# Output recombination moved onto PSUM halves with the FFN folded into the accumulators, a TensorE turn for the last weights, and re-timed statistics and early work

A Trainium2 kernel in Tile, reviewed for correctness before it was run.

## The reference

~~~python
import numpy as np
import jax
import jax.numpy as jnp
def _softmax(x, axis=-1):
    return jax.nn.softmax(x, axis=axis)
def _gelu(x):
    return jax.nn.gelu(x, approximate=True)
def _silu(x):
    return jax.nn.silu(x)
def _sigmoid(x):
    return jax.nn.sigmoid(x)
def _layernorm(x, axis=-1, eps=1e-05):
    m = jnp.mean(x, axis=axis, keepdims=True)
    v = jnp.var(x, axis=axis, keepdims=True)
    return (x - m) / jnp.sqrt(v + eps)
def _scatter_add(tgt, idx, src, axis=0):
    return tgt.at[idx].add(src)
def _segment_sum(src, seg, n):
    return jax.ops.segment_sum(src, seg, n)
kernel_name = 'mk_prb_d1_jaxref_r8_0d6f52'
def setup_inputs(seed: int=0):
    np.random.seed(seed)
    _w = jnp.asarray
    def _L0_attn_setup():
        import jax, jax.numpy as jnp
        import numpy as np
        DIM_IN, DIM_K, DIM_V, N_QUERY = (128, 128, 128, 8)
        def _kaiming_uniform(key, shape):
            fan_in = shape[-2] if len(shape) > 1 else shape[-1]
            gain = 1.0 / np.sqrt(3.0)
            bound = gain * np.sqrt(3.0 / fan_in)
            return jax.random.uniform(key, shape, jnp.float32, -bound, bound)
        key = jax.random.key(seed)
        kx, kq, kk, kv, ko = jax.random.split(key, 5)
        x = jax.random.normal(kx, (4, 256, DIM_IN), dtype=jnp.float32)
        proj_q = _kaiming_uniform(kq, (N_QUERY, DIM_IN, DIM_K))
        proj_k = _kaiming_uniform(kk, (DIM_IN, DIM_K))
        proj_v = _kaiming_uniform(kv, (DIM_IN, DIM_V))
        proj_o = _kaiming_uniform(ko, (N_QUERY, DIM_IN, DIM_V))
        return {'x': x, 'proj_q': proj_q, 'proj_k': proj_k, 'proj_v': proj_v, 'proj_o': proj_o}
    _L0_attn_in = _L0_attn_setup()
    def _L0_ffn_setup():
        import jax, jax.numpy as jnp
        import numpy as np
        A, M, H = (4, 128, 128)
        E, N = (8, 512)
        key = jax.random.key(seed)
        kx, k1, k2 = jax.random.split(key, 3)
        x = jax.random.normal(kx, (A, M, H), dtype=jnp.float32)
        w1 = jax.random.normal(k1, (E, H, N), dtype=jnp.float32) * 0.02
        w2 = jax.random.normal(k2, (E, N, H), dtype=jnp.float32) * 0.02
        return {'x': x, 'w1': w1, 'w2': w2}
    _L0_ffn_in = _L0_ffn_setup()
    _d = {'L0_attn_x': _L0_attn_in['x'], 'L0_attn_proj_q': _L0_attn_in['proj_q'], 'L0_attn_proj_k': _L0_attn_in['proj_k'], 'L0_attn_proj_v': _L0_attn_in['proj_v'], 'L0_attn_proj_o': _L0_attn_in['proj_o'], 'L0_ffn_w1': _L0_ffn_in['w1'], 'L0_ffn_w2': _L0_ffn_in['w2']}
    _x0 = _d['L0_attn_x']
    _d['L0_attn_x'] = jax.random.normal(jax.random.fold_in(jax.random.key(seed), 1), (8, 1024, 128), dtype=_x0.dtype)
    del _x0
    return _d
def reference(L0_attn_x, L0_attn_proj_q, L0_attn_proj_k, L0_attn_proj_v, L0_attn_proj_o, L0_ffn_w1, L0_ffn_w2):
    def _L0_attn_ref(x, proj_q, proj_k, proj_v, proj_o):
        import jax, jax.numpy as jnp
        import numpy as np
        DIM_IN, DIM_K, DIM_V, N_QUERY = (128, 128, 128, 8)
        def _kaiming_uniform(key, shape):
            fan_in = shape[-2] if len(shape) > 1 else shape[-1]
            gain = 1.0 / np.sqrt(3.0)
            bound = gain * np.sqrt(3.0 / fan_in)
            return jax.random.uniform(key, shape, jnp.float32, -bound, bound)
        Q = jnp.einsum('bnd,hdk->bhnk', x, proj_q)
        K = jnp.einsum('bmd,dk->bmk', x, proj_k)
        V = jnp.einsum('bmd,dv->bmv', x, proj_v)
        logits = jnp.einsum('bhnk,bmk->bhnm', Q, K)
        weights = jax.nn.softmax(logits, axis=-1)
        O = jnp.einsum('bhnm,bmv->bhnv', weights, V)
        Y = jnp.einsum('bhnv,hdv->bnd', O, proj_o)
        return Y
    def _L0_ffn_ref(x, w1, w2):
        import jax, jax.numpy as jnp
        import numpy as np
        A, M, H = (4, 128, 128)
        E, N = (8, 512)
        mid = jnp.einsum('amh,ehn->aemn', x, w1)
        out = jnp.einsum('aemn,enh->amh', mid, w2)
        return out
    x = L0_attn_x
    xn = _layernorm(x, axis=-1)
    x = x + _L0_attn_ref(xn, L0_attn_proj_q, L0_attn_proj_k, L0_attn_proj_v, L0_attn_proj_o) + _L0_ffn_ref(xn, L0_ffn_w1, L0_ffn_w2)
    return x
_drawn_inputs = setup_inputs
def setup_inputs(seed=0):
    import zlib
    import numpy as np
    out = dict(_drawn_inputs(seed))
    spreads = {}
    factors = {}
    for name, (base, spread) in spreads.items():
        noise = np.random.default_rng([zlib.crc32(name.encode()), seed]).standard_normal(out[name].shape)
        drawn = base * np.exp(spread * noise) if base else spread * noise
        out[name] = jnp.asarray(drawn.astype(out[name].dtype))
    for name, factor in factors.items():
        out[name] = (out[name] * factor).astype(out[name].dtype)
    return out
~~~

## The kernel before

This version passed the check below.

~~~python
from contextlib import ExitStack
import concourse.bass as bass
import concourse.tile as tile
from concourse import mybir
from concourse.bass import ts
from concourse.masks import make_identity
from concourse._compat import with_exitstack
F32 = mybir.dt.float32
AF = mybir.ActivationFunctionType
ALU = mybir.AluOpType
AX = mybir.AxisListType
PSUM = bass.MemoryType.PSUM
@with_exitstack
def kernel_body(
    ctx: ExitStack,
    tc: tile.TileContext,
    x: bass.AP,
    proj_q: bass.AP,
    proj_k: bass.AP,
    proj_v: bass.AP,
    proj_o: bass.AP,
    w1: bass.AP,
    w2: bass.AP,
    out: bass.AP,
):
    nc = tc.nc
    ctx.enter_context(tc.manual_schedule())
    P = 128
    HP = P // 2
    EPS = 1e-5
    B, S, D = x.shape
    H = proj_q.shape[0]
    NE, _, NF = w1.shape
    NB = S // P
    GN = 4
    GS = GN * P
    NFC = NF // P
    Q = 32
    NQ = P // Q
    HC = NB // 2
    assert D == P and S == 2 * GS and NB == 2 * GN and NF == GS and H == 2 * GN
    assert NE * NFC == 32 and B >= 2
    NS = B * H * NB
    LAG = 12
    const = ctx.enter_context(tc.tile_pool(name="const", bufs=1))
    batch = ctx.enter_context(tc.tile_pool(name="batch", bufs=2))
    work = ctx.enter_context(tc.tile_pool(name="work", bufs=2))
    small = ctx.enter_context(tc.tile_pool(name="small", bufs=4))
    ps_sc = ctx.enter_context(tc.tile_pool(name="ps_sc", bufs=2, space=PSUM))
    ps_acc = ctx.enter_context(tc.tile_pool(name="ps_acc", bufs=1, space=PSUM))
    def blocks(t):
        return t.rearrange("p (c d) -> p c d", d=P)
    def slot(name):
        return ps_sc.tile([P, S], F32, tag="sc", name=name)
    banks = [0]
    def bank(name):
        banks[0] = (banks[0] + 1) % 3
        return ps_acc.tile([P, GS], F32, tag=f"acc{banks[0]}", name=name)
    xs, xns, xnTs, qTs, vfs = {}, {}, {}, {}, {}
    def load_x(b, parts, queue):
        xs[b] = batch.tile([P, NB, D], F32, tag="x", name=f"x_{b}")
        rows = x[b].rearrange("(c p) d -> p c d", p=P)
        n = NB // parts
        for i in range(parts):
            queue.dma_start(xs[b][:, ts(i, n), :], rows[:, ts(i, n), :])
    def scratch(tag, size, pool=work, bufs=None):
        return pool.tile([P, size], F32, tag=tag, name=f"scratch_{tag}", bufs=bufs)
    TURNED = NQ * NB * Q * GN
    VF = GN * 7 * HC * HP
    s_q = scratch("turned", TURNED)
    wk, wq = s_q[:, :P], blocks(s_q[:, P : P + H * P])
    wkT = s_q[:, (H + 1) * P : (H + 2) * P]
    wqT = blocks(s_q[:, (H + 2) * P : (2 * H + 2) * P])
    wkqT = blocks(s_q[:, (H + 1) * P : (H + 3) * P])
    s_v = scratch("vf", VF, batch)
    wv, wo = s_v[:, :P], blocks(s_v[:, P : P + H * P])
    wvT = s_v[:, (H + 1) * P : (H + 2) * P]
    woT = blocks(s_v[:, (H + 2) * P : (2 * H + 2) * P])
    w1T = blocks(s_v[:, (2 * H + 2) * P : (2 * H + 2 + NE * NFC) * P])
    w1s = blocks(scratch("g1", TURNED, bufs=1))
    w2s = blocks(scratch("g0", TURNED))
    nc.scalar.dma_start(wk, proj_k)
    nc.scalar.dma_start(wq[:, :1], proj_q[:1].rearrange("h d k -> d h k"))
    load_x(0, 2, nc.sync)
    nc.scalar.dma_start(wq[:, 1:], proj_q[1:].rearrange("h d k -> d h k"))
    nc.sync.dma_start(wv, proj_v)
    nc.sync.dma_start(
        w1s.rearrange("p (e c) x -> p e (c x)", e=NE), w1.rearrange("e h n -> h e n")
    )
    nc.sync.dma_start(wo, proj_o.rearrange("h d v -> d h v"))
    nc.sync.dma_start(
        w2s.rearrange("p (e c) h -> p e c h", e=NE), w2.rearrange("e (c p) h -> p e c h", p=P)
    )
    ident = const.tile([P, P], F32, tag="ident", name="ident")
    make_identity(nc, ident)
    eps = const.tile([P, 1], F32, tag="eps", name="eps")
    nc.gpsimd.memset(eps, EPS)
    warm = const.tile([P, 2], F32, tag="warm", name="warm")
    nc.scalar.activation(warm[:, 0:1], eps, AF.Sqrt)
    sel = const.tile([P, 3, P], F32, tag="sel", name="sel")
    nc.gpsimd.memset(sel, 0.0)
    lo, hi = slice(0, HP), slice(HP, P)
    for k, rows, cols in (
        (0, lo, lo),
        (0, hi, lo),
        (0, hi, hi),
        (1, lo, hi),
        (1, hi, hi),
        (2, lo, hi),
        (2, hi, lo),
    ):
        nc.gpsimd.tensor_copy(sel[rows, k, cols], ident[rows, rows])
    wqk = const.tile([P, H, P], F32, tag="wqk", name="wqk")
    wvo = const.tile([P, H, P], F32, tag="wvo", name="wvo")
    wf = const.tile([P, P], F32, tag="wf", name="wf")
    moments = const.tile([P, B, NB, 2], F32, tag="moments", name="moments")
    rstd = const.tile([P, B, NB], F32, tag="rstd", name="rstd")
    def transposed(dst, srcs, name, copy):
        pt = blocks(bank(name))
        for c, src in enumerate(srcs):
            nc.tensor.transpose(pt[:, c, :], src, ident)
        copy(dst, pt[:, : len(srcs), :])
    def wqk_product(first, n):
        pt = blocks(bank(f"pwqk_{first}"))
        for c in range(n):
            nc.tensor.matmul(
                pt[:, c, :], lhsT=wqT[:, first + c, :], rhs=wkT, start=True, stop=True
            )
        nc.scalar.copy(wqk[:, first : first + n, :], pt[:, :n, :])
    def wvo_product(g):
        pt = bank(f"pwvo_{g}")
        nc.tensor.matmul(pt, lhsT=wvT, rhs=woT[:, ts(g, GN), :], start=True, stop=True)
        nc.scalar.copy(wvo[:, ts(g, GN), :], blocks(pt))
    pwf = []
    def ffn_weights(k):
        if k == 0:
            pwf.append(ps_acc.tile([P, GS], F32, tag="acc3", name="pwf"))
        n = NE * NFC
        for i in range(8 * k, 8 * k + 8):
            nc.tensor.matmul(
                pwf[0][:, :P],
                lhsT=w1T[:, i, :],
                rhs=w2s[:, i, :],
                start=(i == 0),
                stop=(i == n - 1),
            )
        if k == 3:
            nc.scalar.copy(wf, pwf.pop()[:, :P])
    def row_stats(src, b, chunks):
        st = small.tile([P, len(chunks), 6], F32, tag="st", name=f"st_{b}_{chunks[0]}")
        for i, c in enumerate(chunks):
            nc.vector.bn_stats(st[:, i, :], src[:, c, :])
            nc.vector.bn_aggr(moments[:, b, c, :], st[:, i, :])
    def row_scale(b0, b1, c0=0, c1=NB):
        r = rstd[:, b0:b1, c0:c1]
        nc.scalar.activation(r, moments[:, b0:b1, c0:c1, 1], AF.Sqrt, bias=eps)
        nc.vector.reciprocal(r, r)
    def normalize(b, engine, chunks):
        if b not in xns:
            xns[b] = batch.tile([P, NB, D], F32, tag="xn", name=f"xn_{b}")
        for c in chunks:
            engine.tensor_scalar(
                xns[b][:, c, :],
                xs[b][:, c, :],
                moments[:, b, c, 0:1],
                rstd[:, b, c : c + 1],
                ALU.subtract,
                ALU.mult,
            )
    def xn_t(b, g=None):
        if b not in xnTs:
            xnTs[b] = batch.tile([P, S], F32, tag="xnT", name=f"xnT_{b}")
        if g is None:
            pt, first, n = slot(f"pxn_{b}"), 0, NB
        else:
            pt, first, n = bank(f"pxn_{b}_{g}"), g * GN, GN
        for c in range(n):
            nc.tensor.transpose(pt[:, ts(c, P)], xns[b][:, first + c, :], ident)
        nc.scalar.copy(xnTs[b][:, first * P : (first + n) * P], pt)
    def both_halves(dst, lhsT, rhs):
        for half in range(2):
            r = ts(half, HP)
            nc.tensor.matmul(dst[r], lhsT=lhsT[:, r], rhs=rhs, start=True, stop=True)
    def queries(u, g=None, copy=nc.scalar.copy):
        b, h = divmod(u, H)
        if u not in qTs:
            qTs[u] = work.tile([P, S], F32, tag="qT", name=f"qT_{u}")
        if g is None:
            pq, cols = slot(f"pq_{u}"), (0, 1)
        else:
            pq, cols = bank(f"pq_{u}_{g}"), (g,)
        for k, c in enumerate(cols):
            both_halves(pq[:, ts(k, GS)], wqk[:, h, :], xnTs[b][:, ts(c, GS)])
        copy(qTs[u][:, cols[0] * GS : (cols[-1] + 1) * GS], pq)
    def values(s, c):
        b, k = divmod(s, 2)
        if c == 0:
            vfs[s] = batch.tile([P, GN, 7, HC, HP], F32, tag="vf", name=f"vf_{s}")
        vf = vfs[s]
        if s == 0:
            pv = [bank(f"pv_{s}_{c}_{g}") for g in range(2)]
        else:
            both = slot(f"pv_{s}_{c}")
            pv = [both[:, ts(g, GS)] for g in range(2)]
        for g in range(2):
            both_halves(pv[g], xnTs[b][:, ts(c + g * HC, P)], wvo[:, ts(k, GN), :])
        v1, v2 = (t.rearrange("p (h j x) -> p h j x", h=GN, j=2) for t in pv)
        b11, b12, b21, b22 = v1[:, :, 0], v1[:, :, 1], v2[:, :, 0], v2[:, :, 1]
        t1, t2, t3, t4 = vf[:, :, 4, c], vf[:, :, 5, c], vf[:, :, 6, c], vf[:, :, 3, c]
        nc.scalar.copy(vf[:, :, 0, c], b11)
        nc.scalar.copy(vf[:, :, 1:3, c], v2)
        nc.vector.tensor_sub(t1, b12, vf[:, :, 0, c])
        nc.vector.tensor_sub(t3, vf[:, :, 2, c], b12)
        nc.vector.tensor_sub(t2, b22, t1)
        nc.vector.tensor_sub(t4, b21, t2)
    sums, es, turned, g0s, g1s, f1s, f4s = {}, {}, {}, {}, {}, {}, {}
    def logits(i):
        u, n = divmod(i, NB)
        pl = slot(f"pl_{i}")
        for g in range(2):
            both_halves(
                pl[:, ts(g, GS)], qTs[u][:, ts(n, P)], xnTs[u // H][:, ts(g, GS)]
            )
        nmax = small.tile([P, 1], F32, tag="nmax", name=f"nmax_{i}")
        nc.vector.reduce_max(nmax, pl, AX.X, negate=True)
        sums[i] = small.tile([P, 1], F32, tag="sums", name=f"sums_{i}")
        es[i] = work.tile([P, S], F32, tag="e", name=f"e_{i}")
        nc.scalar.activation(es[i], pl, AF.Exp, bias=nmax, accum_out=sums[i])
    def divide(i):
        rinv = small.tile([P, 1], F32, tag="rinv", name=f"rinv_{i}")
        nc.vector.reciprocal(rinv, sums.pop(i))
        nc.scalar.mul(es[i], es[i], rinv)
    def weights_t(i):
        k, j = divmod(i, GN)
        if j == 0:
            turned[k] = work.tile([P, NQ, NB, GN, Q], F32, tag="turned", name=f"turned_{k}")
        nc.vector.transpose(
            turned[k].rearrange("p k c t q -> p c k t q")[:, :, :, j, :],
            es.pop(i).rearrange("p (c k q) -> p c k q", k=NQ, q=Q),
        )
        if j == GN - 1:
            move_blocks(k)
    def move_blocks(k):
        src = turned.pop(k)
        u, g = divmod(k, 2)
        dst = work.tile(
            [P, NQ, NB, GN, Q], F32, tag=f"g{g}", name=f"g{g}_{u}", bufs=2 - g
        )
        (g1s if g else g0s)[u] = dst
        for r in range(NQ):
            for d in range(NQ):
                nc.sync.dma_start(dst[ts(d, Q), r], src[ts(r, Q), d])
    def key_half(t, a):
        return t[:, :, ts(a, HC)].rearrange("p r c t q -> p r c (t q)")
    def form(name, u):
        return work.tile([P, NQ, HC, GN * Q], F32, tag="f", name=f"{name}_{u}")
    def sum_early(u):
        f1s[u] = form("f1", u)
        nc.gpsimd.tensor_add(f1s[u], key_half(g0s[u], 0), key_half(g0s[u], 1))
    def sums_late(u, engine):
        x1, x2 = key_half(g0s[u], 0), key_half(g0s[u], 1)
        y1, y2 = key_half(g1s[u], 0), key_half(g1s[u], 1)
        engine.tensor_sub(x1, y1, x1)
        engine.tensor_sub(x2, f1s[u], y1)
        f4s[u] = form("f4", u)
        engine.tensor_sub(f4s[u], y2, x2)
    accs = {}
    def pair(u, j):
        b, h = divmod(u, H)
        if h == 0 and j == 0:
            accs[b] = [
                ps_acc.tile([P, GS], F32, tag=f"acc{k}", name=f"acc{k}_{b}") for k in range(4)
            ]
        vf = vfs[u // GN]
        x1, x2 = key_half(g0s[u], 0), key_half(g0s[u], 1)
        if j < 2:
            acc, first, last = 3, 0, 1
            halves = ((x2, 3, j), (x2, 3, j + 2))
        else:
            acc, c = divmod(j - 2, HC)
            first, last = acc * HC + 2, acc * HC + 5
            if acc == 0:
                halves = ((key_half(g1s[u], 1), 1, c), (key_half(g1s[u], 0), 0, c))
            elif acc == 1:
                halves = ((f1s[u], 4, c), (x1, 6, c))
            else:
                halves = ((f4s[u], 2, c), (x2, 5, c))
        for half, (w, f, c) in enumerate(halves):
            nc.tensor.matmul(
                accs[b][acc][ts(half, HP)],
                lhsT=vf[:, u % GN, f, c, :],
                rhs=w[:, :, c, :],
                start=(h == 0 and j == first),
                stop=(h == H - 1 and j == last),
            )
    ends = {}
    def in_order(t):
        return t.rearrange("p (r t q) -> p t r q", r=NQ, q=Q)
    def by_query(t):
        return t.rearrange("p (t r q) -> p t r q", t=GN, q=Q)
    def collect(b, k):
        acc = in_order(accs[b][k])
        if k == 3:
            two = [batch.tile([P, 2, GS], F32, tag="xn", name=f"end{n}_{b}") for n in range(2)]
            ends[b] = [t[:, n] for t in two for n in range(2)]
        e, g, j, m = (by_query(t) for t in ends[b])
        if k == 3:
            nc.scalar.copy(j[lo], acc[lo])
            nc.scalar.copy(m[hi], acc[hi])
        elif k == 0:
            nc.scalar.copy(e, acc)
        elif k == 1:
            nc.scalar.copy(m[lo], acc[lo])
            nc.vector.tensor_add(j[hi], acc[hi], e[hi])
        else:
            nc.scalar.copy(g[hi], acc[hi])
            nc.vector.tensor_add(g[lo], acc[lo], m[lo])
            nc.vector.tensor_add(j[hi], acc[hi], j[hi])
            del accs[b]
    def rows_out(b):
        po = slot(f"po_{b}")
        e, g, j, m = ends.pop(b)
        for c in range(NB):
            terms = ((j, 0), (m, 2)) if c < GN else ((e, 0), (g, 1))
            nc.tensor.matmul(
                po[:, ts(c, P)], lhsT=xnTs[b][:, ts(c, P)], rhs=wf, start=True, stop=False
            )
            for n, (t, k) in enumerate(terms):
                nc.tensor.matmul(
                    po[:, ts(c, P)],
                    lhsT=t[:, ts(c % GN, P)],
                    rhs=sel[:, k, :],
                    start=False,
                    stop=(n == 1),
                )
        nc.vector.tensor_add(xs[b], blocks(po), xs[b])
    def store(b):
        nc.sync.dma_start(out[b].rearrange("(c p) d -> p c d", p=P), xs.pop(b))
    def one(t):
        return t.rearrange("p (c x) -> p c x", c=1)
    def w1_part(k):
        copy = nc.vector.tensor_copy if k % 2 else nc.scalar.copy
        transposed(w1T[:, ts(k, GN)], [w1s[:, GN * k + c] for c in range(GN)], f"pw1_{k}", copy)
    def wq_part(first, last):
        transposed(
            wqT[:, first:last], [wq[:, h] for h in range(first, last)], f"pwq_{first}", nc.scalar.copy
        )
    def wo_part(g):
        heads = range(g * GN, (g + 1) * GN)
        transposed(woT[:, ts(g, GN)], [wo[:, h] for h in heads], f"pwo_{g}", nc.scalar.copy)
    CA, CB = range(GN), range(GN, NB)
    transposed(wkqT, [wk, wq[:, 0]], "pwk", nc.scalar.copy)
    row_stats(xs[0], 0, CA)
    row_scale(0, 1, 0, GN)
    wqk_product(0, 1)
    normalize(0, nc.vector, CA)
    xn_t(0, 0)
    row_stats(xs[0], 0, CB)
    row_scale(0, 1, GN, NB)
    nc.scalar.activation(warm[:, 1:2], eps, AF.Exp)
    normalize(0, nc.vector, CB)
    queries(0, 0, nc.vector.tensor_copy)
    xn_t(0, 1)
    early = {
        0: [lambda: queries(0, 1), lambda: wq_part(1, 5), lambda: wq_part(5, 8)],
        1: [lambda: wqk_product(1, 4), lambda: wqk_product(5, 3)],
        2: [lambda: queries(1, 0), lambda: w1_part(0), lambda: w1_part(1)],
        3: [lambda: queries(1, 1), lambda: w1_part(2), lambda: w1_part(3)],
        4: [
            lambda: w1_part(4),
            lambda: w1_part(5),
            lambda: transposed(one(wvT), [wv], "pwv", nc.scalar.copy),
            lambda: ffn_weights(0),
        ],
        5: [lambda: w1_part(6), lambda: w1_part(7), lambda: ffn_weights(1)],
        6: [lambda: wo_part(0), lambda: wo_part(1), lambda: ffn_weights(2)],
        7: [lambda: wvo_product(0), lambda: wvo_product(1), lambda: ffn_weights(3)],
        8: [lambda: values(0, 0)],
        9: [lambda: values(0, 1)],
        10: [lambda: values(0, 2)],
        11: [lambda: values(0, 3)],
    }
    PAIRS = (2, 2, 1, 2)
    stat_rows = {}
    stat_order = [(b, c) for b in range(2, B) for c in range(0, NB, 2)]
    def stat_load(b):
        stat_rows[b] = batch.tile([P, NB, D], F32, tag="xn", name=f"xstat_{b}")
        nc.scalar.dma_start(stat_rows[b], x[b].rearrange("(c p) d -> p c d", p=P))
    def stat_part(b, c):
        row_stats(stat_rows[b], b, (c, c + 1))
        if c + 2 == NB:
            del stat_rows[b]
    done = 0
    total = 14 * B * H
    for i in range(NS + LAG + 8):
        m = i % GN
        if i < NS:
            logits(i)
        if 0 <= i - 1 < NS:
            weights_t(i - 1)
        if i < NS:
            divide(i)
        v, n = divmod(i - LAG, NB)
        if n == 6 and 0 <= v + 1 < B * H:
            sum_early(v + 1)
        if i >= LAG:
            for _ in range(PAIRS[m]):
                if done < total:
                    pair(*divmod(done, 14))
                    done += 1
            if n == 0 and v < B * H:
                sums_late(v, nc.gpsimd if v + 1 < B * H else nc.vector)
        for task in early.get(i, ()):
            task()
        if i % NB == 0 and i > 0 and i // NB + 1 < B * H:
            queries(i // NB + 1)
        if i % NB == GN and i >= LAG:
            s, r = divmod(i + 20, 32)
            if s < 2 * B:
                values(s, r // NB)
        b, r = divmod(i + 45, H * NB)
        if b > 0 and b < B:
            if r == 0:
                load_x(b, 1, nc.scalar)
            elif r == 10:
                normalize(b, nc.gpsimd, range(NB))
            elif r == 19:
                xn_t(b)
        if i == 8:
            stat_load(1)
        if 12 <= i < 16:
            stat_part(1, 2 * (i - 12))
        if i == 17:
            row_scale(1, 2)
        p, r = divmod(i - 40, 4)
        if 0 <= p < B - 2 and r == 0:
            stat_load(p + 2)
        k = i - 43
        if 0 <= k < len(stat_order):
            stat_part(*stat_order[k])
        if k == len(stat_order):
            row_scale(2, B)
        b, r = divmod(i - 69, H * NB)
        if 0 <= b < B:
            if r == 0:
                collect(b, 3)
            elif r == 3:
                collect(b, 0)
            elif r == 5:
                collect(b, 1)
            elif r == 7:
                collect(b, 2)
            elif r == 9:
                rows_out(b)
            elif r == 12:
                store(b)
    assert done == total and not ends and not xs
_INS = [
    "L0_attn_x",
    "L0_attn_proj_q",
    "L0_attn_proj_k",
    "L0_attn_proj_v",
    "L0_attn_proj_o",
    "L0_ffn_w1",
    "L0_ffn_w2",
]
_OUTS = [((8, 1024, 128), "float32")]
def kernel(**inputs):
    import numpy as _np
    import concourse.bacc as _bacc
    import concourse.tile as _tile
    from concourse import mybir as _mybir
    from concourse.bass_utils import run_bass_kernel_spmd as _run
    nc = _bacc.Bacc("TRN2", target_bir_lowering=False, num_devices=1)
    arrays, args = {}, []
    for name in _INS:
        a = _np.ascontiguousarray(inputs[name])
        arrays[f"in_{name}_dram"] = a
        args.append(nc.dram_tensor(f"in_{name}_dram", a.shape, _mybir.dt.from_np(a.dtype), kind="ExternalInput").ap())
    for i, (shape, dtype) in enumerate(_OUTS):
        dt = _mybir.dt.from_np(_np.dtype(dtype))
        args.append(nc.dram_tensor(f"out_{i}_dram", shape, dt, kind="ExternalOutput").ap())
    with _tile.TileContext(nc) as tc:
        kernel_body(tc, *args)
    r = _run(nc, [arrays], core_ids=[0])
    got = tuple(r.results[0][f"out_{i}_dram"] for i in range(len(_OUTS)))
    return got[0]
~~~

## The change

The change drops the selector matmuls at the end of each batch. The seven Winograd products are combined by adds that read either half of the accumulator banks, and the dense FFN term is accumulated directly into four of those half-banks. Output rows then need only plain transposes. The final four weight blocks are turned on TensorE, avoiding the DMA block moves at the tail. Statistics for later batches are spread over every second step, and early setup work uses four banks, with the value subtractions deferred by one step, to even out engine load.

~~~diff
--- before.py
+++ after.py
@@ -43,19 +43,20 @@
     NS = B * H * NB
     LAG = 12
     const = ctx.enter_context(tc.tile_pool(name="const", bufs=1))
     batch = ctx.enter_context(tc.tile_pool(name="batch", bufs=2))
+    late = ctx.enter_context(tc.tile_pool(name="late", bufs=1))
     work = ctx.enter_context(tc.tile_pool(name="work", bufs=2))
     small = ctx.enter_context(tc.tile_pool(name="small", bufs=4))
     ps_sc = ctx.enter_context(tc.tile_pool(name="ps_sc", bufs=2, space=PSUM))
     ps_acc = ctx.enter_context(tc.tile_pool(name="ps_acc", bufs=1, space=PSUM))
     def blocks(t):
         return t.rearrange("p (c d) -> p c d", d=P)
     def slot(name):
         return ps_sc.tile([P, S], F32, tag="sc", name=name)
-    banks = [0]
+    banks, pwf = [0], []
     def bank(name):
-        banks[0] = (banks[0] + 1) % 3
+        banks[0] = (banks[0] + 1) % (3 if pwf else 4)
         return ps_acc.tile([P, GS], F32, tag=f"acc{banks[0]}", name=name)
     xs, xns, xnTs, qTs, vfs = {}, {}, {}, {}, {}
     def load_x(b, parts, queue):
         xs[b] = batch.tile([P, NB, D], F32, tag="x", name=f"x_{b}")
@@ -96,21 +97,9 @@
     eps = const.tile([P, 1], F32, tag="eps", name="eps")
     nc.gpsimd.memset(eps, EPS)
     warm = const.tile([P, 2], F32, tag="warm", name="warm")
     nc.scalar.activation(warm[:, 0:1], eps, AF.Sqrt)
-    sel = const.tile([P, 3, P], F32, tag="sel", name="sel")
-    nc.gpsimd.memset(sel, 0.0)
     lo, hi = slice(0, HP), slice(HP, P)
-    for k, rows, cols in (
-        (0, lo, lo),
-        (0, hi, lo),
-        (0, hi, hi),
-        (1, lo, hi),
-        (1, hi, hi),
-        (2, lo, hi),
-        (2, hi, lo),
-    ):
-        nc.gpsimd.tensor_copy(sel[rows, k, cols], ident[rows, rows])
     wqk = const.tile([P, H, P], F32, tag="wqk", name="wqk")
     wvo = const.tile([P, H, P], F32, tag="wvo", name="wvo")
     wf = const.tile([P, P], F32, tag="wf", name="wf")
     moments = const.tile([P, B, NB, 2], F32, tag="moments", name="moments")
@@ -130,9 +119,8 @@
     def wvo_product(g):
         pt = bank(f"pwvo_{g}")
         nc.tensor.matmul(pt, lhsT=wvT, rhs=woT[:, ts(g, GN), :], start=True, stop=True)
         nc.scalar.copy(wvo[:, ts(g, GN), :], blocks(pt))
-    pwf = []
     def ffn_weights(k):
         if k == 0:
             pwf.append(ps_acc.tile([P, GS], F32, tag="acc3", name="pwf"))
         n = NE * NFC
@@ -208,12 +196,14 @@
         b11, b12, b21, b22 = v1[:, :, 0], v1[:, :, 1], v2[:, :, 0], v2[:, :, 1]
         t1, t2, t3, t4 = vf[:, :, 4, c], vf[:, :, 5, c], vf[:, :, 6, c], vf[:, :, 3, c]
         nc.scalar.copy(vf[:, :, 0, c], b11)
         nc.scalar.copy(vf[:, :, 1:3, c], v2)
-        nc.vector.tensor_sub(t1, b12, vf[:, :, 0, c])
-        nc.vector.tensor_sub(t3, vf[:, :, 2, c], b12)
-        nc.vector.tensor_sub(t2, b22, t1)
-        nc.vector.tensor_sub(t4, b21, t2)
+        def rest():
+            nc.vector.tensor_sub(t1, b12, vf[:, :, 0, c])
+            nc.vector.tensor_sub(t3, vf[:, :, 2, c], b12)
+            nc.vector.tensor_sub(t2, b22, t1)
+            nc.vector.tensor_sub(t4, b21, t2)
+        return rest
     sums, es, turned, g0s, g1s, f1s, f4s = {}, {}, {}, {}, {}, {}, {}
     def logits(i):
         u, n = divmod(i, NB)
         pl = slot(f"pl_{i}")
@@ -229,8 +219,22 @@
     def divide(i):
         rinv = small.tile([P, 1], F32, tag="rinv", name=f"rinv_{i}")
         nc.vector.reciprocal(rinv, sums.pop(i))
         nc.scalar.mul(es[i], es[i], rinv)
+    def weights_t_pe(i):
+        k, j = divmod(i, GN)
+        u = k // 2
+        if j == 0:
+            g1s[u] = work.tile([P, NQ, NB, GN, Q], F32, tag="g1", name=f"g1_{u}", bufs=1)
+        e = es.pop(i)
+        pt = slot(f"pe_{i}")
+        for c in range(NB):
+            nc.tensor.transpose(pt[:, ts(c, P)], e[:, ts(c, P)], ident)
+        for a, copy in enumerate((nc.scalar.copy, nc.vector.tensor_copy)):
+            copy(
+                g1s[u][:, :, ts(a, HC), j].rearrange("p r c q -> p c r q"),
+                pt[:, ts(a, GS)].rearrange("p (c r q) -> p c r q", c=HC, q=Q),
+            )
     def weights_t(i):
         k, j = divmod(i, GN)
         if j == 0:
             turned[k] = work.tile([P, NQ, NB, GN, Q], F32, tag="turned", name=f"turned_{k}")
@@ -281,59 +285,72 @@
             first, last = acc * HC + 2, acc * HC + 5
             if acc == 0:
                 halves = ((key_half(g1s[u], 1), 1, c), (key_half(g1s[u], 0), 0, c))
             elif acc == 1:
-                halves = ((f1s[u], 4, c), (x1, 6, c))
+                halves = ((x1, 6, c), (f1s[u], 4, c))
             else:
-                halves = ((f4s[u], 2, c), (x2, 5, c))
+                halves = ((x2, 5, c), (f4s[u], 2, c))
         for half, (w, f, c) in enumerate(halves):
             nc.tensor.matmul(
                 accs[b][acc][ts(half, HP)],
                 lhsT=vf[:, u % GN, f, c, :],
                 rhs=w[:, :, c, :],
                 start=(h == 0 and j == first),
                 stop=(h == H - 1 and j == last),
             )
-    ends = {}
+    row_diffs, ends = {}, {}
+    def row_diff(b):
+        row_diffs[b] = late.tile([P, GS], F32, tag="diff", name=f"diff_{b}")
+        nc.gpsimd.tensor_sub(row_diffs[b], xnTs[b][:, GS:], xnTs[b][:, :GS])
+    def ffn(b, k):
+        xn0, xn1 = xnTs[b][:, :GS], xnTs[b][:, GS:]
+        terms = (
+            ((0, lo, xn1), (1, hi, xn0)) if k == 0 else ((3, lo, xn0), (2, hi, row_diffs.pop(b)))
+        )
+        for acc, half, rows in terms:
+            nc.tensor.matmul(
+                accs[b][acc][half],
+                lhsT=wf[:, half],
+                rhs=rows.rearrange("d (t r q) -> d r t q", t=GN, q=Q),
+                start=False,
+                stop=False,
+            )
     def in_order(t):
         return t.rearrange("p (r t q) -> p t r q", r=NQ, q=Q)
     def by_query(t):
         return t.rearrange("p (t r q) -> p t r q", t=GN, q=Q)
     def collect(b, k):
-        acc = in_order(accs[b][k])
         if k == 3:
-            two = [batch.tile([P, 2, GS], F32, tag="xn", name=f"end{n}_{b}") for n in range(2)]
-            ends[b] = [t[:, n] for t in two for n in range(2)]
-        e, g, j, m = (by_query(t) for t in ends[b])
+            tiles = [batch.tile([P, 2, GS], F32, tag="xn", name=f"end{n}_{b}") for n in range(2)]
+            ends[b] = [t[:, n] for t in tiles for n in range(2)]
+            ends[b].append(late.tile([P, GS], F32, tag="end", name=f"end_{b}"))
+        y0, y1, p1, c1, c2 = (by_query(t) for t in ends[b])
+        top, bot = (in_order(accs[b][k][half]) for half in (lo, hi))
+        add = nc.vector.tensor_add
         if k == 3:
-            nc.scalar.copy(j[lo], acc[lo])
-            nc.scalar.copy(m[hi], acc[hi])
+            nc.scalar.copy(c1[lo], bot)
+            add(c1[lo], top, c1[lo])
         elif k == 0:
-            nc.scalar.copy(e, acc)
+            nc.scalar.copy(p1[hi], bot)
+            nc.scalar.copy(p1[lo], bot)
+            add(c1[lo], bot, c1[lo])
+            add(y1[lo], top, p1[lo])
         elif k == 1:
-            nc.scalar.copy(m[lo], acc[lo])
-            nc.vector.tensor_add(j[hi], acc[hi], e[hi])
+            add(c1[lo], top, c1[lo])
+            add(c1[hi], bot, p1[hi])
+            add(c2[hi], top, c1[hi])
         else:
-            nc.scalar.copy(g[hi], acc[hi])
-            nc.vector.tensor_add(g[lo], acc[lo], m[lo])
-            nc.vector.tensor_add(j[hi], acc[hi], j[hi])
+            add(y0[lo], top, c1[lo])
+            add(y0[hi], top, c2[hi])
+            add(y1[hi], bot, c1[hi])
+            add(y1[hi], top, y1[hi])
             del accs[b]
     def rows_out(b):
         po = slot(f"po_{b}")
-        e, g, j, m = ends.pop(b)
+        y0, y1, *_ = ends.pop(b)
         for c in range(NB):
-            terms = ((j, 0), (m, 2)) if c < GN else ((e, 0), (g, 1))
-            nc.tensor.matmul(
-                po[:, ts(c, P)], lhsT=xnTs[b][:, ts(c, P)], rhs=wf, start=True, stop=False
-            )
-            for n, (t, k) in enumerate(terms):
-                nc.tensor.matmul(
-                    po[:, ts(c, P)],
-                    lhsT=t[:, ts(c % GN, P)],
-                    rhs=sel[:, k, :],
-                    start=False,
-                    stop=(n == 1),
-                )
+            y = y0 if c < GN else y1
+            nc.tensor.transpose(po[:, ts(c, P)], y[:, ts(c % GN, P)], ident)
         nc.vector.tensor_add(xs[b], blocks(po), xs[b])
     def store(b):
         nc.sync.dma_start(out[b].rearrange("(c p) d -> p c d", p=P), xs.pop(b))
     def one(t):
@@ -389,57 +406,69 @@
     def stat_part(b, c):
         row_stats(stat_rows[b], b, (c, c + 1))
         if c + 2 == NB:
             del stat_rows[b]
-    done = 0
-    total = 14 * B * H
+    jobs = []
+    for u in range(B * H):
+        jobs.extend((pair, u, j) for j in range(14))
+        if u % H == H // 2:
+            jobs.extend((ffn, u // H, k) for k in range(2))
+    jobs.reverse()
+    later = None
     for i in range(NS + LAG + 8):
         m = i % GN
         if i < NS:
             logits(i)
-        if 0 <= i - 1 < NS:
+        for task in early.get(i, ()):
+            wait = task()
+        if 0 <= i - 1 < NS - GN:
             weights_t(i - 1)
+        if later:
+            later()
+        later = wait if GN * 2 <= i < LAG else None
         if i < NS:
             divide(i)
         v, n = divmod(i - LAG, NB)
         if n == 6 and 0 <= v + 1 < B * H:
             sum_early(v + 1)
         if i >= LAG:
-            for _ in range(PAIRS[m]):
-                if done < total:
-                    pair(*divmod(done, 14))
-                    done += 1
+            for _ in range(min(PAIRS[m] + (n == 0 and v % H == H // 2 + 1) * 2, len(jobs))):
+                job, *args = jobs.pop()
+                job(*args)
             if n == 0 and v < B * H:
                 sums_late(v, nc.gpsimd if v + 1 < B * H else nc.vector)
-        for task in early.get(i, ()):
-            task()
+        if NS - GN <= i - 1 < NS:
+            weights_t_pe(i - 1)
         if i % NB == 0 and i > 0 and i // NB + 1 < B * H:
             queries(i // NB + 1)
         if i % NB == GN and i >= LAG:
             s, r = divmod(i + 20, 32)
             if s < 2 * B:
-                values(s, r // NB)
+                values(s, r // NB)()
         b, r = divmod(i + 45, H * NB)
         if b > 0 and b < B:
             if r == 0:
                 load_x(b, 1, nc.scalar)
             elif r == 10:
                 normalize(b, nc.gpsimd, range(NB))
-            elif r == 19:
+            elif r == 20:
                 xn_t(b)
+        b, r = divmod(i - 23, H * NB)
+        if r == 0 and b < B:
+            row_diff(b)
         if i == 8:
             stat_load(1)
         if 12 <= i < 16:
             stat_part(1, 2 * (i - 12))
         if i == 17:
             row_scale(1, 2)
-        p, r = divmod(i - 40, 4)
+        p, r = divmod(i - 38, 8)
         if 0 <= p < B - 2 and r == 0:
             stat_load(p + 2)
-        k = i - 43
-        if 0 <= k < len(stat_order):
+        k, r = divmod(i - 43, 2)
+        if r == 0 and 0 <= k < len(stat_order):
             stat_part(*stat_order[k])
-        if k == len(stat_order):
+        if i == 43 + 2 * len(stat_order):
             row_scale(2, B)
         b, r = divmod(i - 69, H * NB)
         if 0 <= b < B:
             if r == 0:
@@ -449,13 +478,13 @@
             elif r == 5:
                 collect(b, 1)
             elif r == 7:
                 collect(b, 2)
-            elif r == 9:
+            elif r == 10:
                 rows_out(b)
-            elif r == 12:
+            elif r == 13:
                 store(b)
-    assert done == total and not ends and not xs
+    assert not jobs and not ends and not xs and not es
 _INS = [
     "L0_attn_x",
     "L0_attn_proj_q",
     "L0_attn_proj_k",
~~~

## The check

The check is the build for the chip, then a run in the instruction-level simulator with its race detector on. The run must end, and the outputs must be finite and agree with the reference within bounds. The ways it can end:

A. it passes
B. a data race: two accesses to the same memory (SBUF, PSUM or DRAM) that nothing orders, a PSUM bank conflict among them
C. a semaphore race: a wait that different increments can meet, or an increment or clear that is not ordered with a wait and can change what the wait sees
D. deadlock or hang: instructions wait on each other for ever, whether the build finds the cycle, the simulator stops, or the run times out
E. NaN or inf turns up in an output or on the way
F. wrong values: finite, but they differ from the reference by more than the check allows
G. a read of memory that was never written or still holds another tile's data, or an access out of bounds
H. the build refuses the kernel: no space, an operand or instruction that the hardware rules do not allow, or a check of the builder such as low-precision accumulation
I. the chip stops the program with an error

## The review, before the run

`tc.manual_schedule()` is taken to keep each engine in written order. The old step numbers fit some tags tightly. For example, `g1` was rewritten at step 8u+16, one step after its last reader at 8u+15.

**Least trusted: tag `xn` in `batch`, two slots.** It holds `xn_b`, `xstat_b` and both `end` tiles.
- Old timing: loads every 4 steps from 40 and statistics at 43..66, so all were finished before `collect(0, 3)` at 69.
- New timing: `divmod(i - 38, 8)` loads b=2..7 at 38, 46, 54, 62, 70, 78. `divmod(i - 43, 2)` reads b=4 at 59..65, b=5 at 67, 69, 71, 73, and b=6 at 75..81.
- At 69 `collect(0, 3)` first writes `c1`, which lies in `end1_0`. It takes the slot `xstat_4` left at 65. The other slot holds `xstat_5` until 73.
- At 70 `stat_load(6)` issues `nc.scalar.dma_start` into a third tile. The ACT queue must wait for VectorE's `bn_stats` of step 73.
- VectorE cannot get there. `divide(71)` needs `sums[71]` from the Exp of step 71, which sits behind that DMA on ACT. This is a cycle.
- Even past that, `add(y1[lo], top, p1[lo])` at 72 is the first write of `end0_0`. The slots would be held by `end1_0` (read until 76) and `xstat_6` (read until 81 by later VectorE work). VectorE would wait on itself.

**Second doubtful place: `g1`, `bufs=1`, at the tail.**
- `weights_t_pe(508)` runs at i=509 and first writes `g1s[63]`.
- The pairs of u=62 run from 508: j=0,1 at 508, j=2,3 at 509, j=4 at 510, j=5,6 at 511. Pairs j=2..5 read `g1s[62]`.
- The copies out of `pe_508` therefore wait for pair (62,5) on TensorE.
- TensorE reaches the transposes of `pe_509` at 510 first. Of the two `sc` slots, `pe_509` needs the one held by `pe_508`, so this is another cycle.
- The old code wrote `g1s[63]` at 512, after those reads.

**Checked and found safe**
- Early banks: `values(0, c)` uses banks 1,2 / 3,0 / 1,2 / 3,0. Each `rest()` runs one step later, before its pair of banks is reused. The last runs at 12, ahead of `pair(0, 0)`.
- `pwf` holds acc3 during steps 4..7, when rotation is modulo 3.
- Job count: 14·64+16 jobs. The two extra pops at `v % H == H // 2 + 1` keep pairs aligned, so j=0,1 still read raw `x2` before `sums_late`.
- Accumulators: acc3, 0, 1, 2 finish at 68, 71, 73, 75 and are collected at 69, 72, 74, 76. The next batch first writes them at 76, 77, 79, 81.
- `ffn` uses `start=False` after every half-bank has been started, and before the stopping pairs.
- Algebra: y1 is P1+P2 over P1+P6+P5+P3. y0 is P1+P6+P7+P4 over P1+P6+P7+P5. The FFN terms land right: `xn0` through P5 also reaches y1's high half, and `row_diff` in P3 corrects it.
- `weights_t_pe` layout: (c r q) goes to [r, c, j, q], matching `move_blocks`.
- `diff` and `end` in `late` have one user per batch, and `row_diff` at 23+64b follows `xn_t`.
- `x`: the store at 82 precedes the load at 83. `row_scale(2, B)` at 91 precedes `normalize(2)` at 93.
- PSUM: 4+4 banks.
- SBUF: about 211,520 bytes per partition against about 212,992 usable (the Trainium skill, "SBUF — State Buffer"). It fits, narrowly.
- Each new add takes one PSUM and one SBUF input. The half-to-half shift is through dim 0, starting at partition 64.

The numerics look sound. The slot orders at steps 70–72 and 509–511 do not close. They would survive only if the builder may move work within an engine.

Chances: A 8%, B 1%, C 1%, D 81%, E 1%, F 1%, G 3%, H 4%, I 0%.

Forecast: D

## The result

The version deadlocked.

~~~text
DeadlockException: Deadlock detected!
Tile xstat_6_2189 (needed by I-2190, InstDMACopy from kernel.py::405) is waiting for a slot of tag 'xn' of pool 'batch' (bufs=2); all of that tag's slots are held by end1_0_2169, xstat_5_1962.
Tile pq_10_2250 (needed by I-2251, InstMatmult from kernel.py::171) is waiting for a slot of tag 'sc' of pool 'ps_sc' (bufs=2); all of that tag's slots are held by pl_71_2191, pl_72_2214.
Tile f1_8_2298 (needed by I-2299, InstTensorTensor from kernel.py::263) is waiting for a slot of tag 'f' of pool 'work' (bufs=2); all of that tag's slots are held by f1_7_2067, f4_7_2131.
If the tiles on a line above must be live at the same time, raise bufs= for their tag or give some of them another tag.
  line 512, in kernel: with _tile.TileContext(nc) as tc:
~~~

## The repair

A later version passed the same check. Against the failing version:

~~~diff
--- before.py
+++ after.py
@@ -39,7 +39,7 @@
     NQ = P // Q
     HC = NB // 2
     assert D == P and S == 2 * GS and NB == 2 * GN and NF == GS and H == 2 * GN
-    assert NE * NFC == 32 and B >= 2
+    assert NE * NFC == 32 and 2 <= B <= 8
     NS = B * H * NB
     LAG = 12
     const = ctx.enter_context(tc.tile_pool(name="const", bufs=1))
@@ -224,7 +224,7 @@
         k, j = divmod(i, GN)
         u = k // 2
         if j == 0:
-            g1s[u] = work.tile([P, NQ, NB, GN, Q], F32, tag="g1", name=f"g1_{u}", bufs=1)
+            g1s[u] = work.tile([P, NQ, NB, GN, Q], F32, tag="turned", name=f"g1_{u}")
         e = es.pop(i)
         pt = slot(f"pe_{i}")
         for c in range(NB):
@@ -399,7 +399,6 @@
     }
     PAIRS = (2, 2, 1, 2)
     stat_rows = {}
-    stat_order = [(b, c) for b in range(2, B) for c in range(0, NB, 2)]
     def stat_load(b):
         stat_rows[b] = batch.tile([P, NB, D], F32, tag="xn", name=f"xstat_{b}")
         nc.scalar.dma_start(stat_rows[b], x[b].rearrange("(c p) d -> p c d", p=P))
@@ -461,14 +460,16 @@
             stat_part(1, 2 * (i - 12))
         if i == 17:
             row_scale(1, 2)
-        p, r = divmod(i - 38, 8)
-        if 0 <= p < B - 2 and r == 0:
-            stat_load(p + 2)
-        k, r = divmod(i - 43, 2)
-        if r == 0 and 0 <= k < len(stat_order):
-            stat_part(*stat_order[k])
-        if i == 43 + 2 * len(stat_order):
-            row_scale(2, B)
+        for first in (2, 5):
+            n = min(3, B - first)
+            k, r = divmod(i - 38 - (first > 2) * H * NB, 8)
+            if r == 0 and 0 <= k < n:
+                stat_load(first + k)
+            k, r = divmod(i - 43 - (first > 2) * H * NB, 2)
+            if r == 0 and 0 <= k < n * GN:
+                stat_part(first + k // GN, 2 * (k % GN))
+            if r == 0 and k == n * GN and n > 0:
+                row_scale(first, first + n)
         b, r = divmod(i - 69, H * NB)
         if 0 <= b < B:
             if r == 0:
~~~

## Which parts matter

Each of these was run through the same check:

- only the part of the repair at lines 42 to 42 (from `assert NE * NFC == 32 and B >= 2`) of the failing version: deadlocked, as before
- only the part of the repair at lines 227 to 227 (from `g1s[u] = work.tile([P, NQ, NB, GN, Q], F32, tag="g1", name=f"g1_{u}", `) of the failing version: deadlocked, as before
- only the part of the repair at lines 464 to 471 (from `p, r = divmod(i - 38, 8)`) of the failing version: deadlocked ("DeadlockException: Deadlock detected! / Tile g1_63_13588 (needed by I-13598, InstTensorCopy from kernel.py::233) is waiting for a slot of tag 'g1' of pool 'work' (bufs=1); all of that tag's slots are held by g1_62_13453. / Tile pe_509_13615 (needed by I-13616, InstMatmult from kernel.py::231) is waiting for a slot of tag 'sc' of pool 'ps_sc' (bufs=2); all of that tag's slots are held by pe_508_13589, pl_510_13600.")
- the repair without its part at lines 42 to 42 (from `assert NE * NFC == 32 and B >= 2`) of the failing version: passed the check
- the repair without its part at lines 227 to 227 (from `g1s[u] = work.tile([P, NQ, NB, GN, Q], F32, tag="g1", name=f"g1_{u}", `) of the failing version: deadlocked ("DeadlockException: Deadlock detected! / Tile g1_63_13588 (needed by I-13598, InstTensorCopy from kernel.py::233) is waiting for a slot of tag 'g1' of pool 'work' (bufs=1); all of that tag's slots are held by g1_62_13453. / Tile pe_509_13615 (needed by I-13616, InstMatmult from kernel.py::231) is waiting for a slot of tag 'sc' of pool 'ps_sc' (bufs=2); all of that tag's slots are held by pe_508_13589, pl_510_13600.")
- the repair without its part at lines 402 to 402 (from `stat_order = [(b, c) for b in range(2, B) for c in range(0, NB, 2)]`) of the failing version: passed the check

## Why

At least two slot cycles are in the failing version. The tool reported the first, and the runs of parts show the second.

**First cycle: tag `xn`, two slots.** Statistics were stretched by `p, r = divmod(i - 38, 8)` and `k, r = divmod(i - 43, 2)`. Loads of `xstat_2` to `xstat_7` now fall at steps 38, 46, 54, 62, 70 and 78. Batch 5 is read at 67, 69, 71 and 73.

In code order:
- Step 62 writes `xstat_5`.
- Step 69, `collect(0, 3)`, first writes `c1`, which lies in `end1_0`. That is a holder until the adds of step 76.
- Step 70 ends with `stat_load(6)`, a DMA on the ScalarE queue that first writes `xstat_6`. This is the waiter. Both holders stand before it, and their releasing reads stand after it.
- Step 71: the Exp of `logits(71)` is behind that DMA on ScalarE. `divide(71)` on VectorE needs its `sums`. The `bn_stats` of steps 71 and 73 on `xstat_5` come after `divide(71)` on VectorE.

So `xstat_5` is never released. The other two lines follow:
- `pl_71` and `pl_72` wait for their Exp, so `pq_10` (`queries(10)`, step 72) finds no `sc` slot and TensorE stops.
- Pairs (7,9) to (7,13), from step 73, never run. `f1_7` and `f4_7` stay held, and `f1_8` (`sum_early(8)`, step 74) waits.

The old schedule loaded at 40 to 60 and read the last rows at step 66, before step 69.

**Second cycle: tag `g1`, `bufs=1`.** At step 509 `weights_t_pe(508)` writes `g1_63` with a ScalarE copy. Its holder, `g1_62`, is still to be read by pair (62,4) at step 510 and pair (62,5) at step 511. At step 510 TensorE meets the transposes into `pe_509`. `pe_508` waits for the blocked copies. `pl_510` waits for an Exp behind the ScalarE copy. TensorE therefore never reaches pair (62,5). This is what the tool prints when only the statistics are repaired. In the old code the write was a DMA on the sync queue at step 512.

**The repair.** Two parts are needed; either one alone deadlocks.
- The statistics loop runs batches 2 to 4 at steps 38 to 65, with `row_scale(2, 5)` at 67. Batches 5 to 7 run one batch period later, at 102 to 129, with the scale at 131. No statistics tile is live while the `end` tiles hold `xn`. This cures the cycle.
- `g1_63` takes tag `"turned"`, with two slots of the same shape. `turned_127` is no longer made, and `turned_125` was moved out at step 504, so a slot can come free without pair (62,5). This also cures it and adds no slot.

The assertion `2 <= B <= 8` records that two groups of three cover at most batch 7. Removing the unused `stat_order` is tidying. The check passed with each of these two left out in turn.

**Not settled.** Whether a third `xn` slot would fit and suffice was not run. Nor is it shown whether later steps of the stretched schedule would have deadlocked as well, since the build stops at the first.

## On a chip

The build stopped, so no program for a chip existed. If the same order and waits were emitted, ScalarE would hang: the Trainium skill's "DMA: Bandwidth & Descriptors" says a DMA's semaphore wait is held on the issuing sequencer, and the code puts the Exp that must run first behind that DMA. This is inference, not run.

## The review in hindsight

The review was right, and the deciding step was the timeline of tag `xn`: "At 70 `stat_load(6)` issues `nc.scalar.dma_start` into a third tile", followed by "`divide(71)` needs `sums[71]` from the Exp of step 71, which sits behind that DMA on ACT". It found the waiter, both holders and the engine order that closes the loop. The tool names the same three tiles.

It also named the `g1` cycle, which the failing build never reached and which the runs of parts confirmed. One link there was thin: "Of the two `sc` slots, `pe_509` needs the one held by `pe_508`". A free `pl_510` would have served as well, and the review did not say why it stays held. The reason is in the code: ScalarE is blocked at the copy out of `pe_508`, and the Exp of `logits(510)` comes after that copy.

## What to carry to other kernels

When work that shares a slot tag is spread over more steps, write out for every tile of the tag the step of its first write and of its last read, and compare the peak with `bufs`. When a write has to wait for a slot, look at what sits behind it on its engine: if the release depends on that work and the engine keeps the written order, it is a deadlock, not a stall. Moving a write from a DMA queue to a compute engine, or a few steps earlier, needs the same count again. After one deadlock is repaired, look for a second, since the build here reported only the one it reached first.
